# A change to a kernel

A Trainium2 kernel in Tile for eight cores. Each change is traced through the code before it is run; then its result is given, and at the end why.

## The inputs

From the reference program:

~~~python
kernel_name = 'mk_seq_postln_d1_jaxref_r8_8682ca'
_drawn_inputs = setup_float32
def setup_float32(seed: int=0):
    np.random.seed(seed)
    _w = jnp.asarray
    def _L0_attn_setup():
        import jax, jax.numpy as jnp
        import numpy as np
        import math
        B, T, E = (1, 256, 128)
        H = 16
        D = E // H
        L = 64
        key = jax.random.key(0)
        ks = jax.random.split(key, 7)
        s = lambda fan: 1.0 / math.sqrt(fan)
        return {'hidden_states': jax.random.normal(ks[0], (B, T, E), dtype=jnp.float32), 'Wq': jax.random.normal(ks[1], (E, E), dtype=jnp.float32) * s(E), 'Wk_down': jax.random.normal(ks[2], (L, E), dtype=jnp.float32) * s(E), 'Wv_down': jax.random.normal(ks[3], (L, E), dtype=jnp.float32) * s(E), 'q_to_latent': jax.random.normal(ks[4], (H, D, L), dtype=jnp.float32) * s(D), 'v_up': jax.random.normal(ks[5], (H, L, D), dtype=jnp.float32) * s(L), 'Wout': jax.random.normal(ks[6], (E, E), dtype=jnp.float32) * s(E)}
    _L0_attn_in = _L0_attn_setup()
    def _L0_ffn_setup():
        import jax, jax.numpy as jnp
        import numpy as np
        B, S, D = (4, 256, 128)
        E, H, TOP_K = (8, 256, 2)
        key = jax.random.key(0)
        k_x, k_g, k_w1, k_w2, k_w3 = jax.random.split(key, 5)
        s_d = 1.0 / np.sqrt(D)
        s_h = 1.0 / np.sqrt(H)
        return {'x': jax.random.normal(k_x, (B, S, D), dtype=jnp.float32), 'w_gate': jax.random.normal(k_g, (D, E), dtype=jnp.float32) * s_d, 'w1': jax.random.normal(k_w1, (E, D, H), dtype=jnp.float32) * s_d, 'w3': jax.random.normal(k_w3, (E, D, H), dtype=jnp.float32) * s_d, 'w2': jax.random.normal(k_w2, (E, H, D), dtype=jnp.float32) * s_h}
    _L0_ffn_in = _L0_ffn_setup()
    _d = {'L0_attn_hidden_states': _L0_attn_in['hidden_states'], 'L0_attn_Wq': _L0_attn_in['Wq'], 'L0_attn_Wk_down': _L0_attn_in['Wk_down'], 'L0_attn_Wv_down': _L0_attn_in['Wv_down'], 'L0_attn_q_to_latent': _L0_attn_in['q_to_latent'], 'L0_attn_v_up': _L0_attn_in['v_up'], 'L0_attn_Wout': _L0_attn_in['Wout'], 'L0_ffn_w_gate': _L0_ffn_in['w_gate'], 'L0_ffn_w1': _L0_ffn_in['w1'], 'L0_ffn_w3': _L0_ffn_in['w3'], 'L0_ffn_w2': _L0_ffn_in['w2']}
    _x0 = _d['L0_attn_hidden_states']
    _d['L0_attn_hidden_states'] = jax.random.normal(jax.random.fold_in(jax.random.key(0), 1), (16, 512, 128), dtype=_x0.dtype)
    del _x0
    return _d
def setup_float32(seed=0):
    import zlib
    import numpy as np
    out = dict(_drawn_inputs(seed))
    spreads = {}
    factors = {}
    for name, (base, spread) in spreads.items():
        noise = np.random.default_rng([zlib.crc32(name.encode()), seed]).standard_normal(out[name].shape)
        drawn = base * np.exp(spread * noise) if base else spread * noise
        out[name] = jnp.asarray(drawn.astype(out[name].dtype))
    for name, factor in factors.items():
        out[name] = (out[name] * factor).astype(out[name].dtype)
    return out
def setup_inputs():
    return {k: jnp.asarray(v).astype(jnp.bfloat16) for k, v in setup_float32(0).items()}
~~~

## The kernel

This version passes the check below.

~~~python
import concourse.bass as bass
import concourse.tile as tile
from concourse import mybir
BF = mybir.dt.bfloat16
F32 = mybir.dt.float32
ACT = mybir.ActivationFunctionType
ALU = mybir.AluOpType
GROUPS = [list(range(8))]
NB = 2
T = 512
H = 16
NE = 8
def input_shard_spec():
    return {"L0_attn_hidden_states": (("core_a", "core_b", "hbm"), None, None)}
def kernel(tc, ins, outs):
    nc = tc.nc
    hs = ins["L0_attn_hidden_states"]
    out = outs[0]
    with (
        tc.sbuf_pool(name="const", bufs=1) as cp,
        tc.sbuf_pool(name="work", bufs=3) as wp,
        tc.psum_pool(name="big", bufs=3) as bp,
        tc.psum_pool(name="acc", bufs=1) as ap,
        tc.manual_schedule(engines={mybir.EngineType.PE, mybir.EngineType.DVE, mybir.EngineType.Activation}),
    ):
        warm = cp.tile([128, 512], BF, name="warm")
        nc.vector.memset(warm[:], 0.0)
        wact = cp.tile([128, 1], F32, name="wact")
        nc.scalar.activation(wact[:], warm[:, 0:1], ACT.Exp)
        identb = cp.tile([128, 128], BF, name="identb")
        nc.gpsimd.memset(identb[:], 1.0)
        nc.gpsimd.affine_select(identb[:], identb[:], pattern=[[-1, 128]], compare_op=ALU.is_equal, fill=0.0, base=0, channel_multiplier=1)
        q2l = cp.tile([128, 64], BF, name="q2l")
        nc.sync.dma_start(out=q2l[:], in_=ins["L0_attn_q_to_latent"].rearrange("h d l -> (h d) l"))
        x = [cp.tile([128, 4, 128], BF, name=f"x{b}") for b in range(NB)]
        nc.sync.dma_start(out=x[0][:], in_=hs[0].rearrange("(p j) e -> p j e", j=4))
        wkd = cp.tile([64, 128], BF, name="wkd")
        nc.sync.dma_start(out=wkd[:], in_=ins["L0_attn_Wk_down"][:, :])
        wq = cp.tile([128, 128], BF, name="wq")
        nc.sync.dma_start(out=wq[:], in_=ins["L0_attn_Wq"][:, :])
        wvd = cp.tile([64, 128], BF, name="wvd")
        nc.sync.dma_start(out=wvd[:], in_=ins["L0_attn_Wv_down"][:, :])
        vup = cp.tile([64, 16, 8], BF, name="vup")
        nc.sync.dma_start(out=vup[:], in_=ins["L0_attn_v_up"].rearrange("h l d -> l h d"))
        nc.sync.dma_start(out=x[1][:], in_=hs[1].rearrange("(p j) e -> p j e", j=4))
        wout = cp.tile([128, 128], BF, name="wout")
        nc.sync.dma_start(out=wout[:], in_=ins["L0_attn_Wout"][:, :])
        wgb = cp.tile([128, 8], BF, name="wgb")
        nc.sync.dma_start(out=wgb[:], in_=ins["L0_ffn_w_gate"][:, :])
        w1 = cp.tile([128, NE, 256], BF, name="w1")
        nc.sync.dma_start(out=w1[:], in_=ins["L0_ffn_w1"].rearrange("e d h -> d e h"))
        w3 = cp.tile([128, NE, 256], BF, name="w3")
        nc.sync.dma_start(out=w3[:], in_=ins["L0_ffn_w3"].rearrange("e d h -> d e h"))
        w2 = cp.tile([128, NE, 2, 128], BF, name="w2")
        nc.sync.dma_start(out=w2[:], in_=ins["L0_ffn_w2"].rearrange("e (c p) d -> p e c d", p=128))
        hm = cp.tile([128, 16], F32, name="hm")
        nc.gpsimd.memset(hm[:], 1.0)
        nc.gpsimd.affine_select(hm[:], hm[:], pattern=[[-8, 16]], compare_op=ALU.is_ge, fill=0.0, base=0, channel_multiplier=1)
        nc.gpsimd.affine_select(hm[:], hm[:], pattern=[[8, 16]], compare_op=ALU.is_ge, fill=0.0, base=7, channel_multiplier=-1)
        tri = cp.tile([128, 64], BF, name="tri")
        nc.gpsimd.memset(tri[:], 1.0)
        for o in (0, 64):
            nc.gpsimd.affine_select(tri[o : o + 64, :], tri[o : o + 64, :], pattern=[[1, 64]], compare_op=ALU.is_ge, fill=0.0, base=0, channel_multiplier=-1)
        vd = [cp.tile([128, 8, 8, 18], BF, name=f"vd{b}") for b in range(NB)]
        pz = [cp.tile([128, 2, 4, 2, 64], BF, name=f"pz{i}") for i in range(3)]
        xd = [cp.tile([128, 8, 2, 64], BF, name=f"xd{b}") for b in range(NB)]
        def fill_v(b):
            nc.gpsimd.memset(vd[b][:], 0.0)
            nc.gpsimd.memset(vd[b][0:64, :, :, 8:9], 1.0)
            nc.gpsimd.memset(vd[b][64:128, :, :, 17:18], 1.0)
        nc.gpsimd.memset(pz[0][:, :, :, 0, :], 0.0)
        fill_v(0)
        km = [cp.tile([128, 8, 8, 2, 64], BF, name=f"km{b}") for b in range(NB)]
        wvT = cp.tile([128, 128], BF, name="wvT")
        wkT = cp.tile([128, 128], BF, name="wkT")
        wqT = cp.tile([128, 128], BF, name="wqT")
        woutT = cp.tile([128, 128], BF, name="woutT")
        wg = cp.tile([128, 8], F32, name="wg")
        q2lT = cp.tile([64, 128], BF, name="q2lT")
        xT = [cp.tile([128, T], BF, name=f"xT{b}") for b in range(NB)]
        qT = [cp.tile([128, T], BF, name=f"qT{b}") for b in range(NB)]
        kT = [cp.tile([128, T], BF, name=f"kT{b}") for b in range(NB)]
        pvt = [cp.tile([128, 4, 128], BF, name=f"pvt{b}") for b in range(NB)]
        x1 = [cp.tile([128, 4, 128], F32, name=f"x1{b}") for b in range(NB)]
        x1T = [cp.tile([128, T], BF, name=f"x1T{b}") for b in range(NB)]
        xg = [cp.tile([128, NE, T], BF, name=f"xg{b}") for b in range(NB)]
        neghalf = cp.tile([128, 4], F32, name="neghalf")
        identf = cp.tile([128, 128], F32, name="identf")
        iota8 = cp.tile([128, 8], F32, name="iota8")
        def bank(tag="misc"):
            return ap.tile([128, 512], F32, name=tag)
        def big():
            return bp.tile([128, 1024], F32, name="big")
        def tpose(dst, src, copy, ps):
            r, c = src.shape[0], src.shape[1]
            psb = ps[:].bitcast(BF)
            nc.tensor.transpose(psb[0:c, 0:r], src, identb[0:r, 0:r])
            copy(dst, psb[0:c, 0:r])
        def transpose_x(b, ps):
            psb = ps[:].bitcast(BF)
            for n in range(4):
                nc.tensor.transpose(psb[:, n * 128 : (n + 1) * 128], x[b][:, n, :], identb[:])
            return xT[b][:].rearrange("c (p j) -> c p j", j=4), psb[:, 0:512].rearrange("c (j p) -> c p j", j=4)
        def dup_x(b):
            nc.gpsimd.tensor_copy(xd[b][:], xT[b][:].rearrange("p (m s) -> p m s", m=8).unsqueeze(2).to_broadcast([128, 8, 2, 64]))
        def v_mm(b, half, tag):
            ps = bank(tag)
            for m in range(4):
                nc.tensor.matmul(ps[:, m * 128 : (m + 1) * 128], lhsT=xd[b][:, half * 4 + m, :, :].rearrange("p a s -> p (a s)"), rhs=wvT[:], start=True, stop=True)
            return ps[:].rearrange("p (m q a d) -> p m q a d", m=4, q=8, a=2)
        def v_evac(b, half, src):
            m = slice(half * 4, half * 4 + 4)
            nc.vector.tensor_copy(vd[b][0:64, m, :, 0:8], src[0:64, :, :, 0, :])
            nc.vector.tensor_copy(vd[b][64:128, m, :, 9:17], src[64:128, :, :, 1, :])
        def mask_k(b, q):
            for k in range(2):
                nc.vector.tensor_scalar(km[b][:, q, :, k, :], kT[b][:].rearrange("p (m s) -> p m s", m=8), hm[:, 2 * q + k : 2 * q + k + 1], None, op0=ALU.mult)
        def score(dst, b, q, m):
            nc.tensor.matmul(dst, lhsT=km[b][:, q, m, :, :].rearrange("p k s -> p (k s)"), rhs=qT[b][:, m * 64 : 512], start=True, stop=True)
        def expo(dst, src):
            nc.scalar.activation(dst, src, ACT.Exp, scale=0.125)
        def mask(dst, src, n):
            nc.vector.tensor_tensor(dst, src, tri[:].unsqueeze(1).to_broadcast([128, n, 64]), op=ALU.mult)
        def normalise(b, hh, acc):
            rs = wp.tile([128, 4, 8], F32, name="rs")
            a4 = acc[:, 0:288].rearrange("p (n h d) -> p n h d", n=4, h=8)
            nc.vector.reciprocal(rs[:], a4[:, :, :, 8])
            for n in range(4):
                nc.vector.tensor_tensor(
                    pvt[b][:, n, hh * 64 : hh * 64 + 64].rearrange("p (h d) -> p h d", h=8),
                    a4[:, n, :, 0:8],
                    rs[:, n, :].unsqueeze(2).to_broadcast([128, 8, 8]),
                    op=ALU.mult,
                )
        pvq = []
        late = []
        def run_pv(k):
            n = 0
            while pvq and n < k:
                kind, f = pvq[0]
                if kind == "mm":
                    pvq.pop(0)
                    f()
                    n += 1
                else:
                    if n:
                        return
                    pvq.pop(0)
                    f()
                    return
        def run_late():
            while late:
                late.pop(0)()
        def queue_pv(b, w, parts, a3, zz, accs):
            for i in range(2):
                q, a1, a2 = parts[i]
                c0 = (q % 4) * 18
                at = {0: (a1, 0), 1: (a1, 512), 2: (a2, 0), 3: (a2, 512), 4: (a3, i * 256), 5: (a2, 832), 6: (a2, 384), 7: (a1, 960)}
                for n in range(4):
                    for m in range(2 * n + 2):
                        if m == 2 * n + 1:
                            l = zz[:, i, n, :, :].rearrange("p a s -> p (a s)")
                        else:
                            t, o = at[m]
                            o += n * 128 - m * 64
                            l = t[:, o : o + 128]
                        first = w % 2 == 0 and i == 0 and n == 0 and m == 0
                        def mm(l=l, n=n, m=m, q=q, c0=c0, first=first):
                            if first:
                                accs.append(bank("pv"))
                            o = accs[0][:, n * 72 + c0 : n * 72 + c0 + 18]
                            nc.tensor.matmul(o, lhsT=l, rhs=vd[b][:, m, q, :], start=first, stop=m == 2 * n + 1, skip_group_check=True)
                        pvq.append(("mm", mm))
            if w % 2 == 1:
                pvq.append(("norm", lambda: normalise(b, w // 2, accs[0])))
                pvq.append(("gap", lambda: None))
        count = [0]
        def attention(b, side):
            accs = None
            for w in range(4):
                if w % 2 == 0:
                    accs = []
                parts = []
                zz = pz[count[0] % 3]
                count[0] += 1
                for i in range(2):
                    q = 2 * w + i
                    t1 = big()
                    score(t1[:, 0:512], b, q, 0)
                    score(t1[:, 512:960], b, q, 1)
                    score(t1[:, 960:1024], b, q, 7)
                    a1 = wp.tile([128, 1024], BF, name="a1", bufs=6)
                    expo(a1[:], t1[:])
                    run_late()
                    def m1(a1=a1, i=i):
                        mask(a1[:, 0:64].unsqueeze(1), a1[:, 0:64].unsqueeze(1), 1)
                        mask(zz[:, i, 0:4:3, 1, :], a1[:, 512:1024].rearrange("p (c s) -> p c s", s=64)[:, 0:8:7, :], 2)
                    late.append(m1)
                    run_pv(9)
                    next(side, None)
                    t2 = big()
                    score(t2[:, 0:384], b, q, 2)
                    score(t2[:, 384:512], b, q, 6)
                    score(t2[:, 512:832], b, q, 3)
                    score(t2[:, 832:1024], b, q, 5)
                    a2 = wp.tile([128, 1024], BF, name="a2", bufs=6)
                    expo(a2[:], t2[:])
                    run_late()
                    def m2(a2=a2, i=i):
                        e2 = a2[:, 0:512].rearrange("p (c s) -> p c s", s=64)[:, 0:7:6, :]
                        mask(e2, e2, 2)
                        mask(zz[:, i, 1:3, 1, :], a2[:, 512:1024].rearrange("p (c s) -> p c s", s=64)[:, 0:6:5, :], 2)
                    late.append(m2)
                    if b == 0 and q + 1 < 8:
                        mask_k(0, q + 1)
                    run_pv(9)
                    next(side, None)
                    parts.append((q, a1, a2))
                t3 = big()
                for i in range(2):
                    score(t3[:, i * 256 : i * 256 + 256], b, 2 * w + i, 4)
                a3 = wp.tile([128, 512], BF, name="a3", bufs=3)
                expo(a3[:], t3[:, 0:512])
                run_late()
                def m3(a3=a3):
                    e3 = a3[:].rearrange("p (i c s) -> p i c s", i=2, s=64)[:, :, 0, :]
                    mask(e3, e3, 2)
                late.append(m3)
                run_pv(6)
                next(side, None)
                queue_pv(b, w, parts, a3, zz, accs)
        def layernorm(src, n):
            st = wp.tile([128, 4, 6], F32, name="st")
            mv = wp.tile([128, 4, 2], F32, name="mv")
            rstd = wp.tile([128, 4], F32, name="rstd")
            for i in range(n):
                nc.vector.bn_stats(st[:, i, :], src[:, i, :])
            for i in range(n):
                nc.vector.bn_aggr(mv[:, i, :], st[:, i, :])
            nc.vector.tensor_scalar(rstd[:, 0:n], mv[:, 0:n, 1], 1e-5, None, op0=ALU.add)
            nc.gpsimd.tensor_tensor(rstd[:, 0:n], rstd[:, 0:n], neghalf[:, 0:n], op=ALU.pow)
            def scale(dst, eng):
                for i in range(n):
                    eng.tensor_scalar(dst[:, i, :], src[:, i, :], mv[:, i, 0:1], rstd[:, i : i + 1], op0=ALU.subtract, op1=ALU.mult)
            return scale
        def post(b, copy):
            psb = bank()[:].bitcast(BF)
            hT = wp.tile([128, 512], BF, name="hT")
            for n in range(4):
                nc.tensor.transpose(psb[:, n * 128 : (n + 1) * 128], pvt[b][:, n, :], identb[:])
            yield
            copy(hT[:], psb[:, 0:512])
            ps = bank()
            hTj = hT[:].rearrange("c (p j) -> c j p", j=4)
            for j in range(4):
                nc.tensor.matmul(ps[:, j * 128 : (j + 1) * 128], lhsT=hTj[:, j, :], rhs=woutT[:], start=True, stop=True)
            yield
            r = wp.tile([128, 4, 128], F32, name="r")
            nc.vector.tensor_tensor(r[:].rearrange("p n d -> p (n d)"), x[b][:].rearrange("p n d -> p (n d)"), ps[:], op=ALU.add)
            scale = layernorm(r, 4)
            yield
            scale(x1[b], nc.vector)
            ps = bank()
            for n in range(4):
                nc.tensor.transpose(ps[:, n * 128 : (n + 1) * 128], x1[b][:, n, :], identf[:])
            yield
            x1Tf = wp.tile([128, 512], F32, name="x1Tf")
            nc.vector.tensor_copy(x1Tf[:], ps[:])
            copy(x1T[b][:], ps[:])
            ps = bank()
            for n in range(4):
                nc.tensor.matmul(ps[:, n * 8 : (n + 1) * 8], lhsT=x1Tf[:, n * 128 : (n + 1) * 128], rhs=wg[:], start=True, stop=True)
            yield
            lg = wp.tile([128, 4, 8], F32, name="lg")
            nc.vector.tensor_copy(lg[:].rearrange("p n e -> p (n e)"), ps[:, 0:32])
            top = wp.tile([128, 4, 8], F32, name="top")
            ix = wp.tile([128, 4, 8], mybir.dt.uint16, name="ix")
            th = wp.tile([128, 4, 2], F32, name="th2")
            m1 = wp.tile([128, 4, 8], F32, name="m1")
            m2 = wp.tile([128, 4, 8], F32, name="m2")
            g = wp.tile([128, 4, 8], BF, name="g")
            ixf = wp.tile([128, 4, 2], F32, name="ixf")
            for n in range(4):
                nc.vector.max(top[:, n, :], lg[:, n, :])
            nc.vector.tensor_tensor(th[:, :, 0:1], top[:, :, 0:1], top[:, :, 1:2], op=ALU.subtract)
            nc.scalar.activation(th[:, :, 0:1], th[:, :, 0:1], ACT.Tanh, scale=0.5)
            for n in range(4):
                nc.vector.max_index(ix[:, n, :], top[:, n, :], lg[:, n, :])
            nc.vector.tensor_copy(ixf[:], ix[:, :, 0:2])
            nc.vector.tensor_tensor(m1[:], iota8[:].unsqueeze(1).to_broadcast([128, 4, 8]), ixf[:, :, 0:1].to_broadcast([128, 4, 8]), op=ALU.is_equal)
            nc.vector.tensor_tensor(m2[:], iota8[:].unsqueeze(1).to_broadcast([128, 4, 8]), ixf[:, :, 1:2].to_broadcast([128, 4, 8]), op=ALU.is_equal)
            nc.vector.tensor_scalar(th[:, :, 1:2], th[:, :, 0:1], -0.5, 0.5, op0=ALU.mult, op1=ALU.add)
            nc.vector.tensor_scalar(th[:, :, 0:1], th[:, :, 0:1], 0.5, 0.5, op0=ALU.mult, op1=ALU.add)
            nc.vector.tensor_tensor(m2[:], m2[:], th[:, :, 1:2].to_broadcast([128, 4, 8]), op=ALU.mult)
            nc.vector.tensor_tensor(m1[:], m1[:], th[:, :, 0:1].to_broadcast([128, 4, 8]), op=ALU.mult)
            nc.vector.tensor_tensor(g[:], m1[:], m2[:], op=ALU.add)
            psb = bank()[:].bitcast(BF)
            for n in range(4):
                nc.tensor.transpose(psb[0:8, n * 128 : (n + 1) * 128], g[:, n, :], identb[:])
            yield
            gT = wp.tile([8, 512], BF, name="gT")
            nc.vector.tensor_copy(gT[:], psb[0:8, 0:512])
            gd = tc.dram_tile([8, 512], BF, name=f"gd{b}")
            nc.sync.dma_start(out=gd[:], in_=gT[:])
            gb = cp.tile([128, NE, 512], BF, name=f"gb{b}")
            for e in range(0, NE, 4):
                nc.sync.dma_start(out=gb[:, e : e + 4, :], in_=gd[e : e + 4, :].partition_broadcast(128))
            def apply(e):
                nc.vector.tensor_tensor(xg[b][:, e : e + 2, :], gb[:, e : e + 2, :], x1T[b][:].unsqueeze(1).to_broadcast([128, 2, 512]), op=ALU.mult)
            applies[b] = apply
        applies = {}
        def silu(t1):
            u = wp.tile([128, 1024], BF, name="u", bufs=4)
            nc.scalar.activation(u[:], t1[:], ACT.Silu)
            return u
        def times(u, t3):
            hx = wp.tile([128, 1024], BF, name="hx", bufs=4)
            nc.vector.tensor_tensor(hx[:], u[:], t3[:], op=ALU.mult)
            return hx
        def up(dst, w, e, c, rhs):
            nc.tensor.matmul(dst, lhsT=w[:, e, c * 128 : (c + 1) * 128], rhs=rhs, start=True, stop=True)
        class Experts:
            def __init__(self, b, half=None):
                self.b, self.half = b, half
                self.n = NE if half is None else NE // 2
                self.y = None
                self.hx = {}
                self.done = 0
            def h(self, w, rhs, k):
                t = big()
                if self.half is None:
                    for c in range(2):
                        up(t[:, c * 512 : (c + 1) * 512], w, k, c, rhs(k))
                else:
                    for i in range(4):
                        up(t[:, i * 256 : (i + 1) * 256], w, 2 * k + i // 2, i % 2, rhs(2 * k + i // 2))
                return t
            def tok(self):
                return slice(0, 512) if self.half is None else slice(self.half * 256, self.half * 256 + 256)
            def h1(self, k):
                return self.h(w1, lambda e: x1T[self.b][:, self.tok()], k)
            def h3(self, k):
                return self.h(w3, lambda e: xg[self.b][:, e, self.tok()], k)
            def down(self, upto):
                while self.done <= upto:
                    k = self.done
                    self.done += 1
                    if self.y is None:
                        self.y = bank("pv" if self.half in (None, 1) else "misc")
                    hx = self.hx[k]
                    nj, ne, wd = (4, 1, 512) if self.half is None else (2, 2, 256)
                    for j in range(nj):
                        for i in range(2 * ne):
                            nc.tensor.matmul(self.y[:, j * 128 : (j + 1) * 128], lhsT=hx[:, i * wd + j * 128 : i * wd + j * 128 + 128], rhs=w2[:, k * ne + i // 2, i % 2, :], start=(k == 0 and i == 0 and j == 0), stop=(k == self.n - 1 and i == 2 * ne - 1), skip_group_check=True)
        def finish(b, j0, n, y, eng):
            mine = cp.tile([128, n, 128], BF, name=f"mine{b}{j0}")
            every = cp.tile([128, 8, n * 128], BF, name=f"every{b}{j0}")
            r = wp.tile([128, n, 128], F32, name="r")
            nc.vector.tensor_tensor(r[:].rearrange("p n d -> p (n d)"), x1[b][:, j0 : j0 + n, :].rearrange("p n d -> p (n d)"), y[:, 0 : n * 128], op=ALU.add)
            scale = layernorm(r, n)
            yield
            scale(mine, eng)
            with tc.collective(replica_groups=GROUPS, shared_outs=[every[:]], sems=1) as cc:
                (recv,) = cc.sems
                cc.remote_dma_broadcast_einops(every[:], mine[:].rearrange("p n d -> p (n d)"), remote_sem=recv, repeat="R p f -> S p R f")
                cc.wait_inc(recv, 16, acquire=[every[:]])
            nc.sync.dma_start(
                out=out.rearrange("(r b) (p j) d -> b p r j d", b=2, j=4)[b][:, :, j0 : j0 + n, :].rearrange("p r j d -> p r (j d)"),
                in_=every[:],
            )
        fill = bank("pv")
        def keep_warm(n):
            for _ in range(n):
                nc.tensor.matmul(fill[:, 0:256], lhsT=warm[:, 0:128], rhs=warm[:, 0:256], start=True, stop=True)
        keep_warm(7)
        tpose(q2lT[:], q2l[:], nc.vector.tensor_copy, big())
        keep_warm(2)
        ps = big()
        nc.tensor.matmul(ps[:, 0:128], lhsT=wkd[:], rhs=q2lT[:], start=True, stop=True)
        nc.vector.tensor_copy(wkT[:], ps[:, 0:128])
        dst, src = transpose_x(0, big())
        nc.vector.tensor_copy(dst[:, 0:64, :], src[:, 0:64, :])
        nc.scalar.copy(dst[:, 64:128, :], src[:, 64:128, :])
        dup_x(0)
        tpose(wqT[:], wq[:], nc.scalar.copy, big())
        keep_warm(2)
        ps = big()
        nc.tensor.matmul(ps[:, 0:512], lhsT=wkT[:], rhs=xT[0][:], start=True, stop=True)
        nc.scalar.copy(kT[0][:], ps[:, 0:512])
        ps = big()
        nc.tensor.matmul(ps[:, 0:512], lhsT=wqT[:], rhs=xT[0][:], start=True, stop=True)
        nc.vector.tensor_copy(qT[0][:], ps[:, 0:512])
        mask_k(0, 0)
        keep_warm(3)
        for q in range(8):
            nc.gpsimd.memset(km[1][:, q, :, :, :], 0.0)
        def side0():
            ps = bank()
            nc.tensor.matmul(ps[:, 0:128], lhsT=wvd[:], rhs=vup[:].rearrange("l h d -> l (h d)"), start=True, stop=True)
            yield
            nc.vector.tensor_copy(wvT[:], ps[:, 0:128])
            yield
            va, vb = v_mm(0, 0, "misc"), v_mm(0, 1, "pv")
            yield
            v_evac(0, 0, va)
            yield
            v_evac(0, 1, vb)
            fill_v(1)
            for t in pz[1:]:
                nc.gpsimd.memset(t[:, :, :, 0, :], 0.0)
            dst, src = transpose_x(1, bank())
            yield
            nc.vector.tensor_copy(dst, src)
            dup_x(1)
            yield
            ps = bank()
            nc.tensor.matmul(ps[:], lhsT=wkT[:], rhs=xT[1][:], start=True, stop=True)
            yield
            nc.vector.tensor_copy(kT[1][:], ps[:])
            for h in range(H):
                s8 = slice(8 * h, 8 * h + 8)
                nc.sync.dma_start(out=km[1][s8, h // 2, :, h % 2, :], in_=kT[1][s8, :].rearrange("p (m s) -> p m s", m=8))
            yield
            ps = bank()
            nc.tensor.matmul(ps[:], lhsT=wqT[:], rhs=xT[1][:], start=True, stop=True)
            yield
            nc.vector.tensor_copy(qT[1][:], ps[:])
            yield
            va = v_mm(1, 0, "misc")
            yield
            v_evac(1, 0, va)
            yield
            va = v_mm(1, 1, "misc")
            yield
            v_evac(1, 1, va)
            yield
            tpose(woutT[:], wout[:], nc.vector.tensor_copy, bank())
            nc.vector.tensor_copy(wg[:], wgb[:])
            nc.gpsimd.memset(neghalf[:], -0.5)
            nc.gpsimd.tensor_copy(identf[:], identb[:])
            nc.gpsimd.iota(iota8[:], pattern=[[1, 8]], base=0, channel_multiplier=0, allow_small_or_imprecise_dtypes=True)
        def side1():
            for _ in range(8):
                yield
            yield from post(0, nc.vector.tensor_copy)
            for _ in range(5):
                yield
            for e in range(0, NE, 2):
                applies[0](e)
                yield
        sd = side0()
        attention(0, sd)
        for _ in sd:
            pass
        sd = side1()
        attention(1, sd)
        m0 = Experts(0)
        t1 = m0.h1(0)
        u = silu(t1)
        run_late()
        while pvq:
            run_pv(100)
        for _ in sd:
            pass
        t3 = m0.h3(0)
        m0.hx[0] = times(u, t3)
        sd = post(1, nc.scalar.copy)
        next(sd)
        for e in range(1, NE):
            t1 = m0.h1(e)
            t3 = m0.h3(e)
            next(sd, None)
            u = silu(t1)
            m0.hx[e] = times(u, t3)
            m0.down(e - 2)
        for _ in sd:
            pass
        m0.down(NE - 1)
        fin = finish(0, 0, 4, m0.y, nc.gpsimd)
        next(fin)
        for e in range(0, NE, 2):
            applies[1](e)
        for _ in fin:
            pass
        prev = None
        for half in range(2):
            m = Experts(1, half)
            for k in range(m.n):
                t1 = m.h1(k)
                t3 = m.h3(k)
                u = silu(t1)
                m.hx[k] = times(u, t3)
                if k == 0 and prev is not None:
                    prev.down(prev.n - 1)
                    fin = finish(1, 0, 2, prev.y, nc.gpsimd)
                    next(fin)
                elif k == 1 and prev is not None:
                    for _ in fin:
                        pass
                m.down(k - 2)
            prev = m
        prev.down(prev.n - 1)
        for _ in finish(1, 2, 2, prev.y, nc.vector):
            pass
~~~

## The check

Each version is built for the chip and then run in the instruction-level simulator with its race detector on. The run must end, and the outputs must be finite and agree with the reference within bounds. A version can fail by a data race, a semaphore race, a deadlock, NaN or inf, wrong values, a read of memory that it has not written, or a refusal by the build. The simulator fills memory that was never written with NaN and refuses most reads of bytes that still belong to an earlier tile. Tile gives a tile its slot at its first write; tiles of one tag take their slots in the order in which the code first writes them, while other ready work may be reordered; a deadlock over slots is found when the kernel is built.

## Change 1, to the kernel above

~~~diff
--- before.py
+++ after.py
@@ -121,7 +121,9 @@
             nc.scalar.activation(dst, src, ACT.Exp, scale=0.125)
         def mask(dst, src, n):
             nc.vector.tensor_tensor(dst, src, tri[:].unsqueeze(1).to_broadcast([128, n, 64]), op=ALU.mult)
+        normed = set()
         def normalise(b, hh, acc):
+            normed.add((b, hh))
             rs = wp.tile([128, 4, 8], F32, name="rs")
             a4 = acc[:, 0:288].rearrange("p (n h d) -> p n h d", n=4, h=8)
             nc.vector.reciprocal(rs[:], a4[:, :, :, 8])
@@ -132,26 +134,25 @@
                     rs[:, n, :].unsqueeze(2).to_broadcast([128, 8, 8]),
                     op=ALU.mult,
                 )
+        slot = [0]
         pvq = []
         late = []
         def run_pv(k):
             n = 0
-            while pvq and n < k:
-                kind, f = pvq[0]
-                if kind == "mm":
-                    pvq.pop(0)
-                    f()
-                    n += 1
-                else:
-                    if n:
-                        return
-                    pvq.pop(0)
-                    f()
+            while pvq and n < k and pvq[0][0] <= slot[0]:
+                _, kind, f = pvq[0]
+                if kind != "mm" and n:
                     return
-        def run_late():
-            while late:
+                pvq.pop(0)
+                f()
+                n = n + 1 if kind == "mm" else k
+        def run_late(keep=2):
+            while len(late) > keep:
                 late.pop(0)()
         def queue_pv(b, w, parts, a3, zz, accs):
+            last = b == NB - 1 and w == 3
+            ready = slot[0] + 3
+            mine = []
             for i in range(2):
                 q, a1, a2 = parts[i]
                 c0 = (q % 4) * 18
@@ -170,10 +171,12 @@
                                 accs.append(bank("pv"))
                             o = accs[0][:, n * 72 + c0 : n * 72 + c0 + 18]
                             nc.tensor.matmul(o, lhsT=l, rhs=vd[b][:, m, q, :], start=first, stop=m == 2 * n + 1, skip_group_check=True)
-                        pvq.append(("mm", mm))
+                        mine.append((ready, "mm", mm, last and m == 4))
+            mine.sort(key=lambda t: t[3])
+            pvq.extend(t[:3] for t in mine)
             if w % 2 == 1:
-                pvq.append(("norm", lambda: normalise(b, w // 2, accs[0])))
-                pvq.append(("gap", lambda: None))
+                pvq.append((ready, "norm", lambda: normalise(b, w // 2, accs[0])))
+                pvq.append((ready, "gap", lambda: None))
         count = [0]
         def attention(b, side):
             accs = None
@@ -192,12 +195,13 @@
                     a1 = wp.tile([128, 1024], BF, name="a1", bufs=6)
                     expo(a1[:], t1[:])
                     run_late()
-                    def m1(a1=a1, i=i):
+                    def m1(a1=a1, i=i, zz=zz):
                         mask(a1[:, 0:64].unsqueeze(1), a1[:, 0:64].unsqueeze(1), 1)
                         mask(zz[:, i, 0:4:3, 1, :], a1[:, 512:1024].rearrange("p (c s) -> p c s", s=64)[:, 0:8:7, :], 2)
                     late.append(m1)
                     run_pv(9)
                     next(side, None)
+                    slot[0] += 1
                     t2 = big()
                     score(t2[:, 0:384], b, q, 2)
                     score(t2[:, 384:512], b, q, 6)
@@ -206,15 +210,16 @@
                     a2 = wp.tile([128, 1024], BF, name="a2", bufs=6)
                     expo(a2[:], t2[:])
                     run_late()
-                    def m2(a2=a2, i=i):
+                    def m2(a2=a2, i=i, zz=zz):
                         e2 = a2[:, 0:512].rearrange("p (c s) -> p c s", s=64)[:, 0:7:6, :]
                         mask(e2, e2, 2)
                         mask(zz[:, i, 1:3, 1, :], a2[:, 512:1024].rearrange("p (c s) -> p c s", s=64)[:, 0:6:5, :], 2)
                     late.append(m2)
-                    if b == 0 and q + 1 < 8:
-                        mask_k(0, q + 1)
+                    if b == 0 and q + 3 < 8:
+                        mask_k(0, q + 3)
                     run_pv(9)
                     next(side, None)
+                    slot[0] += 1
                     parts.append((q, a1, a2))
                 t3 = big()
                 for i in range(2):
@@ -226,8 +231,9 @@
                     e3 = a3[:].rearrange("p (i c s) -> p i c s", i=2, s=64)[:, :, 0, :]
                     mask(e3, e3, 2)
                 late.append(m3)
-                run_pv(6)
+                run_pv(7)
                 next(side, None)
+                slot[0] += 1
                 queue_pv(b, w, parts, a3, zz, accs)
         def layernorm(src, n):
             st = wp.tile([128, 4, 6], F32, name="st")
@@ -372,9 +378,9 @@
         def keep_warm(n):
             for _ in range(n):
                 nc.tensor.matmul(fill[:, 0:256], lhsT=warm[:, 0:128], rhs=warm[:, 0:256], start=True, stop=True)
-        keep_warm(7)
+        keep_warm(8)
         tpose(q2lT[:], q2l[:], nc.vector.tensor_copy, big())
-        keep_warm(2)
+        keep_warm(3)
         ps = big()
         nc.tensor.matmul(ps[:, 0:128], lhsT=wkd[:], rhs=q2lT[:], start=True, stop=True)
         nc.vector.tensor_copy(wkT[:], ps[:, 0:128])
@@ -383,15 +389,16 @@
         nc.scalar.copy(dst[:, 64:128, :], src[:, 64:128, :])
         dup_x(0)
         tpose(wqT[:], wq[:], nc.scalar.copy, big())
-        keep_warm(2)
+        keep_warm(4)
         ps = big()
         nc.tensor.matmul(ps[:, 0:512], lhsT=wkT[:], rhs=xT[0][:], start=True, stop=True)
         nc.scalar.copy(kT[0][:], ps[:, 0:512])
         ps = big()
         nc.tensor.matmul(ps[:, 0:512], lhsT=wqT[:], rhs=xT[0][:], start=True, stop=True)
         nc.vector.tensor_copy(qT[0][:], ps[:, 0:512])
-        mask_k(0, 0)
-        keep_warm(3)
+        for q in range(3):
+            mask_k(0, q)
+        keep_warm(9)
         for q in range(8):
             nc.gpsimd.memset(km[1][:, q, :, :, :], 0.0)
         def side0():
@@ -440,8 +447,9 @@
             nc.gpsimd.tensor_copy(identf[:], identb[:])
             nc.gpsimd.iota(iota8[:], pattern=[[1, 8]], base=0, channel_multiplier=0, allow_small_or_imprecise_dtypes=True)
         def side1():
-            for _ in range(8):
+            while (0, 1) not in normed:
                 yield
+            yield
             yield from post(0, nc.vector.tensor_copy)
             for _ in range(5):
                 yield
@@ -457,7 +465,8 @@
         m0 = Experts(0)
         t1 = m0.h1(0)
         u = silu(t1)
-        run_late()
+        run_late(0)
+        slot[0] += 10
         while pvq:
             run_pv(100)
         for _ in sd:
~~~

### Trace

1. Hunks in order.
- `normed` set: host-side record inside `normalise`; no buffer.
- `slot = [0]`, `run_pv`, `run_late(keep=2)`: queue entries become `(ready, kind, f)`, and the masks are emitted later. Touches a1, a2, a3, zz and PSUM tag "pv".
- `queue_pv`: `ready = slot[0] + 3`; for b=1, w=3 the m==4 matmuls are sorted last.
- `m1`, `m2` bind `zz=zz`; `slot[0] += 1` follows each step; `mask_k(0, q + 3)` replaces q+1; `run_pv(7)` replaces 6.
- More `keep_warm` on `fill` (tag "pv"); `mask_k(0, q)` for q=0..2 up front.
- `side1` waits for `(0, 1) in normed`, then yields once.
- After attention: `run_late(0)`, `slot[0] += 10`.

2. Mask against matmul. Number the steps s=0..39, five per group W=0..7 (W=4b+w). In step s `run_late()` runs before the append and leaves two entries, so at s=0,1,2 nothing pops, at s=3 the mask of step 0 pops, and generally mask s is emitted in step s+3, before that step's `run_pv`. Group W's last mask is m3 of step 5W+4, emitted in step 5W+7. `queue_pv` runs after the third `slot[0] += 1`, with slot=5W+5, so ready=5W+8. W=0: last mask in step 7, first matmul in step 8. W=3: step 22 against 23. There is one step of slack. The remaining entries after attention(0) stay in `late` and pop in steps 20..22, as W=3 needs.

3. Do late masks write the wrong tile? `a1=a1, i=i, zz=zz` and `a3=a3` are defaults, bound at definition. A delayed m1 of W=0 emitted in step 3, or a W=0 m2 emitted in step 6 after `zz` was rebound to pz[1], still writes pz[0]. The `mm` closure takes `accs` and `b` from the call of `queue_pv`, and `l` as a default.

4. Queue progress by hand. Each group has 2*(2+4+6+8)=40 matmuls; capacities are 9,9,9,9,7; a norm or gap takes a whole step because `n` becomes k.
- W0: step 8:9, 9:16, 10:25, 11:34, 12:40; W1 is not ready until 13.
- W1: 13:9, 14:16, 15:25, 16:34, 17:40. Norm in 18, gap in 19.
- W2: 20:9, 21:18, 22:27, 23:36, 24:40, and W3 takes 3.
- W3: 25:12, 26:21, 27:30, 28:39, 29:40. Norm (0,1) in 30, gap in 31.
- W4: 32:9, 33:18, 34:25, 35:34, 36:40, and W5 takes 3.
- W5: 37:12, 38:21, 39:28. The rest drains afterwards.

5. Can the slower start exhaust the slots of a1/a2 (`bufs=6`) or a3 (`bufs=3`)? Group W+3 reuses group W. An exp that needs a slot whose reading matmuls come later on the in-order PE queue could form a cycle. W3 begins in step 15, W0 ended in 12. W4 in 20, W1 ended in 17. W5 in 25, W2 ended in 24. W6 in 30, W3 ended in 29. W7 is the tight one: its first a1 is written in step 35, when W4 has emitted only 25 matmuls. That tile reuses W4's i=0 a1, whose readers are the first 20, complete by step 34. W7's i=1 a1 comes in step 37, and W4 finished in 36; a3 comes in step 39. Every old reader is emitted before the new first write, with no cycle.

6. The same question for zz, three buffers reused without new tiles: a new mask emitted before an old read would give wrong values. W3's first mask into pz[0] is in step 18 (W0 ended 12); W4's in 23 (W1 ended 17); W5's in 28 (24); W6's in 33 (29); W7's in 38 (36). All writes follow the reads. The zero half is filled by `nc.gpsimd.memset(pz[0][:, :, :, 0, :], 0.0)` and, for pz[1] and pz[2], in side0's step 4, before the matmuls of steps 13 and 20.

7. PSUM "pv", one slot. Order of first writes up to the drain: `fill`, `vb` (side0, step 2, evacuated in step 4), then accs at step 8, 20 (after norm 18), 32 (after norm 30), and (1,1) in the drain. Each follows the reader of its predecessor. The additional `keep_warm` matmuls precede attention and write only `fill`, which nobody reads.

8. Sorted last group: W=7 has w%2==1, so no entry has `first`; moving m==4 back moves no `start`. The m==5 or m==7 matmul with `stop=True` now precedes an m==4 matmul of the same columns. By the Trainium skill's PSUM page, last_mm has no observable effect and the bits stay set until the next first_mm in that bank and quadrant, so m==4 adds. `skip_group_check=True` stands on the call. Each (n, q) column range still receives the same set of products.

9. Drain. After attention slot=40; `run_late(0)` empties the masks, then slot=50, above W7's ready=43. `run_pv(100)`: 12 of W5, return at norm; norm; gap; W6 and W7 together 80; norm; gap. The `while pvq` loop progresses every time and ends. W6 masks ended in step 37, and W7's are emitted by `run_late(0)`.

10. mask_k. q=0..2 are written up front; the a2 step of q emits q+3, covering 3..7. Score q=3 is in step 7; its mask_k was emitted in step 1 (q=0). The last, q=7, is emitted in the a2 step of q=4. No unwritten km[0] is read.

11. side1. `run_pv` precedes `next(side, None)`, so steps 20..29 only yield. Step 30 sees (0,1), and takes the extra yield. `post(0)` runs: 31 transposes of pvt[0] (normalised in 30), 32 hT, 33 layernorm, 34 x1, 35 x1T, 36 gates, 37 gT and the DMAs, followed by waiting yields through 39. `m0.h1(0)` reads x1T[0], already written in 35. The `for _ in sd` after the drain issues the applies before `m0.h3(0)` reads xg[0]. The "misc" bank is read before each next `bank()` there, and side0 ended in step 14, so woutT, wg, identf and iota8 exist.

12. Does side0 still precede the earliest readers? vd[0] is evacuated in steps 3 and 4, and read from step 8. vd[1] is filled by step 13 and read from 32. kT[1] is written in step 7 and read by the DMAs issued there. qT[1] and km[1] are issued by step 9 and read from 20.

13. Weighing. No new operand type, engine or size appears, and no semaphore is written by hand. The riskiest access is the exp of step 35 into the a1 slot of W4 i=0, closed by the 25 matmuls emitted by step 34, with `for i in range(2)` in `queue_pv` placing i=0 first. Next is the mask lag, closed by `ready = slot[0] + 3`. The forecast is a pass; the residual doubt is a miscounted step or the reordered stop.

Verdict before the run: it passes the check (chance of passing: 92 in 100).

### Result

The version passed the check.

## Why change 1 passed

A near version read memory that it had not written, or went out of bounds:

~~~text
concourse.bass_interp.WorkerFailure: Worker process crashed during simulation: 1 (exit code 1), 2 (exit code 1), 3 (exit code 1), 4 (exit code 1), 5 (exit code 1), 6 (exit code 1), 7 (exit code 1), 8 (exit code 1)
Worker 1 raised RuntimeError: Attempt to read data for sbuf tensor pz0_149 (id: 25) accessed memory that's partially uninitialized
(The other workers' errors are in this exception's `raised`, and on stderr.)
~~~

From that version to this one:

~~~diff
--- before.py
+++ after.py
@@ -122,5 +122,7 @@
         def mask(dst, src, n):
             nc.vector.tensor_tensor(dst, src, tri[:].unsqueeze(1).to_broadcast([128, n, 64]), op=ALU.mult)
+        normed = set()
         def normalise(b, hh, acc):
+            normed.add((b, hh))
             rs = wp.tile([128, 4, 8], F32, name="rs")
             a4 = acc[:, 0:288].rearrange("p (n h d) -> p n h d", n=4, h=8)
@@ -194,5 +196,5 @@
                     expo(a1[:], t1[:])
                     run_late()
-                    def m1(a1=a1, i=i):
+                    def m1(a1=a1, i=i, zz=zz):
                         mask(a1[:, 0:64].unsqueeze(1), a1[:, 0:64].unsqueeze(1), 1)
                         mask(zz[:, i, 0:4:3, 1, :], a1[:, 512:1024].rearrange("p (c s) -> p c s", s=64)[:, 0:8:7, :], 2)
@@ -209,5 +211,5 @@
                     expo(a2[:], t2[:])
                     run_late()
-                    def m2(a2=a2, i=i):
+                    def m2(a2=a2, i=i, zz=zz):
                         e2 = a2[:, 0:512].rearrange("p (c s) -> p c s", s=64)[:, 0:7:6, :]
                         mask(e2, e2, 2)
@@ -446,6 +448,7 @@
             nc.gpsimd.iota(iota8[:], pattern=[[1, 8]], base=0, channel_multiplier=0, allow_small_or_imprecise_dtypes=True)
         def side1():
-            for _ in range(8):
+            while (0, 1) not in normed:
                 yield
+            yield
             yield from post(0, nc.vector.tensor_copy)
             for _ in range(5):
~~~

The riskiest point is the lag that the change gives the masks. With `while len(late) > keep:` and `keep=2`, the mask of step s is emitted in step s+3, while `zz = pz[count[0] % 3]` is rebound at the start of every group of five steps. The i=1 masks of group 0, queued in steps 2 and 3, therefore run in steps 5 and 6, when `zz` already names `pz[1]`. `def m1(a1=a1, i=i, zz=zz)` and its twin `m2` bind the buffer at definition, so they still write `pz[0]`.

The near version lacks those two defaults. Its i=1 masks of group 0 go to `pz[1]`. In `pz[0]` the zero half is filled by the memset, but the blocks `pz[0][:, 1, n, 1, :]` are still unwritten when the matmuls of group 0 read them. The matmuls with `m == 2 * n + 1` read `zz[:, i, n, :, :]`; the first of them for i=1 is the 22nd of group 0, in step 10. That agrees with "partially uninitialized" and with the tensor name `pz0_149`; the message does not name the instruction, so this matmul is the likely one. The other lines of the diff, `normed` and the wait in `side1`, mend a different access: with eight yields `post(0)` would start in step 28, before the norm of step 30 completes `pvt[0]`, which is not the tensor that the message names.

The earlier passing kernel had no `zz=zz` either. There `while late:` emptied the list one step later: the last mask using `zz` is queued in step 3 and emitted in step 4, before the rebinding. The deciding rule is Python's late binding of closure variables, which comes from the code.

On a chip. No chip run of this version is shown, and a pass in the simulator leaves that open.

The trace in hindsight. The forecast was right. Step 3 decided it: it asked which tile a delayed mask writes and closed that on the defaults `a1=a1, i=i, zz=zz`. Step 2's lag and the queue counts of step 4 recount correctly: group 0 is read in steps 8 to 12, group 3 ends in 29, group 4 in 36.

Step 9 is false in part: "W7's are emitted by `run_late(0)`". Group 7's first two masks, queued in steps 35 and 36, are emitted in steps 38 and 39; only the last three, from 37 to 39, are left for `run_late(0)`. Step 6 itself has a group 7 mask in step 38. The slip changes nothing, as no group 7 matmul is emitted before the drain.

The pass settles, in the simulator, the doubts of step 13: the step count and the reordered stop.

To carry over. When a change makes queued closures run later, check each variable that they use without a default against the point where the loop rebinds it, and find which buffer the late call then writes and which one its reader expects.
